# A change to a kernel

A Trainium2 kernel in raw Bass. Each change is traced through the code before it is run; then its result is given, and at the end why.

## The inputs

From the reference program:

~~~python
kernel_name = 'mk_adj_ffn_d2_adj_r2_f9a2c1'
~~~

The reference program's inputs, by name, type and shape:

~~~text
x: float32 [1354, 256]
adj: float32 [1354, 1354]
L0_gnn_weight: float32 [256, 256]
L0_gnn_bias: float32 [256]
L0_ffn_gate_w: float32 [8, 256]
L0_ffn_w1: float32 [8, 256, 128]
L0_ffn_b1: float32 [8, 128]
L0_ffn_w2: float32 [8, 128, 256]
L0_ffn_b2: float32 [8, 256]
L0_ffn_sw1: float32 [256, 256]
L0_ffn_sb1: float32 [256]
L0_ffn_sw2: float32 [256, 256]
L0_ffn_sb2: float32 [256]
L1_gnn_W: float32 [256, 256]
L1_ffn_Wq: float32 [256, 256]
L1_ffn_bq: float32 [256]
L1_ffn_Wk: float32 [256, 256]
L1_ffn_bk: float32 [256]
L1_ffn_Wv: float32 [256, 256]
L1_ffn_bv: float32 [256]
L1_ffn_Wo: float32 [256, 256]
L1_ffn_bo: float32 [256]
L1_ffn_g1: float32 [256]
L1_ffn_beta1: float32 [256]
L1_ffn_g2: float32 [256]
L1_ffn_beta2: float32 [256]
L1_ffn_Wg: float32 [256, 8]
L1_ffn_bg: float32 [8]
L1_ffn_W1: float32 [8, 256, 1024]
L1_ffn_b1: float32 [8, 1024]
L1_ffn_W2: float32 [8, 1024, 256]
L1_ffn_b2: float32 [8, 256]
~~~

## The kernel

This version passes the check below. Parts that the changes do not touch are left out, as marked.

~~~python
import numpy as np
import concourse.bass as bass
from concourse import mybir
from contextlib import ExitStack
F32 = mybir.dt.float32
F32R = mybir.dt.float32r
BF16 = mybir.dt.bfloat16
I32 = mybir.dt.int32
U32 = mybir.dt.uint32
ALU = mybir.AluOpType
ACT = mybir.ActivationFunctionType
AX = mybir.AxisListType
P = 128
R = 1354
D = 256
H2 = D // P
T = (R + P - 1) // P
LAST = R - (T - 1) * P
NC = 3
CW = 452
RW = NC * CW
G = (T + 1) // 2
E0, F0, S0 = 8, 128, 256
HEADS, DH = 8, 32
PAIRS = HEADS // 2
KA = 3 * DH
E1, HID = 8, 1024
FC = HID // P
SLOTS = (R + E1 * (P - 1)) // P
BLOB = 2 * H2 * HID + FC + D
NORM_EPS = 1e-8
LN_EPS = 1e-5
def rows(t):
    return P if t < T - 1 else LAST
def cols(t):
    return slice(t * P, t * P + rows(t))
def chunk(c):
    return slice(c * CW, (c + 1) * CW)
def build(nc, x, adjT, w_gnn, b_gnn, gate_wT, w1, b1T, w2, b2, sw1, sb1T, sw2, sb2, w_gnn1T,
          wq, bqT, wk, bkT, wv, bv, wo, bo, g1, beta1, g2, beta2, wg, bg, blob, out):
    ctx = ExitStack()
    with ctx:
        def sb(name, shape, dt=F32):
            return ctx.enter_context(nc.sbuf_tensor(name, shape, dt))
        def sem(name):
            return ctx.enter_context(nc.semaphore(name))
        ps = ctx.enter_context(nc.psum_tensor("ps", [P, 8, 512], F32))
# ... lines 48 to 50 left out
        xn = sb("xn", [P, T, D])
        xT = sb("xT", [P, H2, RW])
# ... lines 53 to 66 left out
        def sbp(name, shape, dt=F32):
            return phase.enter_context(nc.sbuf_tensor(name, shape, dt))
# ... lines 69 to 75 left out
        NE = 2
# ... lines 77 to 80 left out
        EX = E0 + S0 // F0
# ... lines 82 to 97 left out
        wq_s, wk_s, wv_s, wo_s = (sbp(f"w{n}_s", [P, H2, D]) for n in "qkvo")
        bq_s, bk_s = (sbp(f"b{n}_s", [P, H2]) for n in "qk")
        bv_s, bo_s, g1_s, beta1_s = (sbp(f"{n}_s", [P, D]) for n in ("bv", "bo", "g1", "beta1"))
        pr32 = sbp("pr32", [P, 2, RW])
        hi = [sbp(f"{n}_hi", [P, H2, RW], F32R) for n in "qk"]
        lo = [sbp(f"{n}_lo", [P, H2, RW], F32R) for n in "qk"]
        NA = 3
        aug = [sbp(f"{n}_aug", [KA + 1, NA, 2, RW], F32R) for n in "qk"]
        va = sbp("va", [P, T, D])
        ones32 = sbp("ones32", [P, DH])
        NPT = 2
        pt = sbp("pt", [P, NPT, 2, CW])
        acc = sbp("acc", [P, 2, CW])
        rec = sbp("rec", [2 * DH, CW])
        mxp = sbp("mxp", [P, 2, T, 2])
# ... lines 113 to 116 left out
        wg_s = sbp("wg_s", [P, H2, E1])
# ... lines 118 to 120 left out
        before = sbp("before", [P, P], BF16)
# ... lines 122 to 138 left out
        NW = 4
        TL = 3
# ... lines 141 to 146 left out
        xs_d = nc.dram_tensor("xs_scratch", [SLOTS * P, D], F32).ap()
        ys_d = nc.dram_tensor("ys_scratch", [SLOTS * P, D], F32).ap()
# ... lines 149 to 158 left out
            def __init__(self, n):
                self.n, self.tiles = n, n * T
            def wait_tile(self, eng, t):
                eng.wait_ge(ln_done, self.tiles + t + 1)
        class Turn:
            def __init__(self, n):
                self.n, self.groups, self.half = n, n * G, n * G // 2
            def wait_group(self, eng, g):
                eng.wait_ge(turn_even, self.half + g // 2 + 1)
                if g:
                    eng.wait_ge(turn_odd, self.half + (g + 1) // 2)
# ... lines 170 to 217 left out
        tx3 = Turn(3)
        s_dup = sem("pad_columns_doubled")
        s_pr = sem("projection_ready")
        s_pb = sem("projection_biased")
        s_hi = sem("hi_part_ready")
        s_lo = sem("lo_part_ready")
        s_v = sem("v_projected")
        s_vb = sem("v_biased")
        s_aug = [sem(f"pair_operands_{n}") for n in range(NA)]
        s_s1 = sem("scores_for_max_ready")
        s_mx = sem("score_maxima_ready")
        s_neg = sem("negated_maxima_ready")
        s_mt = sem("maxima_turned")
        s_mc = sem("maxima_copied")
# ... lines 232 to 235 left out
        s_ac = sem("head_outputs_copied")
        s_rc = sem("row_sums_inverted")
        s_cx = sem("head_outputs_normalised")
# ... lines 239 to 243 left out
        s_t = sem("moe_input_ready")
# ... lines 245 to 247 left out
        tx4 = Turn(4)
        s_l1 = sem("moe_logits_ready")
# ... lines 250 to 272 left out
        def ln_std(act, s, eps=LN_EPS):
            act.wait_ge(ln_mean, s.tiles + T)
            act.activation(std[:], mv[:, :, 1], ACT.Sqrt, bias=eps_s[:]).then_inc(ln_dev, 1)
        def ln_steps(v, s, src, dst, before=None):
            for t in range(T + 1):
                if t < T:
                    if before:
                        before(t)
                    v.bn_stats(st[:, t, :], src[:, t, :]).then_inc(ln_stats, 1)
                if t:
                    v.wait_ge(ln_stats, s.tiles + t)
                    v.bn_aggr(mv[:, t - 1, :], st[:, t - 1, :]).then_inc(ln_mean, 1)
            v.wait_ge(ln_dev, s.n + 1)
            v.reciprocal(rstd[:], std[:]).then_inc(ln_inv, 1)
            v.wait_ge(ln_inv, s.n + 1)
            for t in range(T):
                v.tensor_scalar(dst[:, t, :], src[:, t, :], mv[:, t, 0:1], rstd[:, t:t + 1],
                                ALU.subtract, ALU.mult).then_inc(ln_done, 1)
        def turn_pe(pe, s, src, ready, banks, before=0):
            for g in range(G):
                pe.wait_ge(ready, before + min(2 * g + 2, T))
                if g >= len(banks):
                    s.wait_group(pe, g - len(banks))
                b = ps[:, banks[g % len(banks)], :].rearrange("p (k c) -> p k c", k=H2)
                for t in range(2 * g, min(2 * g + 2, T)):
                    for k in range(H2):
                        m = pe.transpose(b[:, k, (t - 2 * g) * P:(t - 2 * g) * P + rows(t)],
                                         src[0:rows(t), t, k * P:(k + 1) * P], ident[0:rows(t), 0:rows(t)])
                m.then_inc(turn_turned, 1)
        def turn_copy(eng, s, dst, banks, odd):
            for g in range(odd, G, 2):
                n = sum(rows(t) for t in range(2 * g, min(2 * g + 2, T)))
                eng.wait_ge(turn_turned, s.groups + g + 1)
                b = ps[:, banks[g % len(banks)], :].rearrange("p (k c) -> p k c", k=H2)
                o = dst[:, :, 2 * g * P:2 * g * P + n]
                if odd:
                    eng.tensor_copy(o, b[:, :, 0:n]).then_inc(turn_odd, 1)
                else:
                    eng.activation(o, b[:, :, 0:n], ACT.Copy).then_inc(turn_even, 1)
        def group(g):
            return range(2 * g, min(2 * g + 2, T))
        def gshape(ap, g):
            return ap.rearrange("p (t d) -> p t d", t=2)[0:rows(2 * g), 0:len(group(g)), :]
        def project(pe, src, wait_group, w, done, banks, freed):
            for g in range(G):
                wait_group(pe, g)
                if g >= len(banks):
                    pe.wait_ge(freed, 2 * (g - len(banks) + 1))
                for t in group(g):
                    for k in range(H2):
                        m = pe.matmul(half(banks[g % len(banks)], t)[0:rows(t), :], src[:, k, cols(t)], w[:, k, :],
                                      start=(k == 0), stop=(k == H2 - 1))
                m.then_inc(done, 1)
        def half(bank, t):
            return ps[:, bank, (t % 2) * D:(t % 2 + 1) * D]
        def route(v):
            v.wait_ge(s_lg, 1)
            v.wait_ge(s_init, 5)
            d = ps[:, 4, 0:E0 * T].rearrange("p (t e) -> p t e", e=E0)
            v.tensor_copy(lg[:, 0:T - 1, :], d[:, 0:T - 1, :])
            v.tensor_copy(lg[0:LAST, T - 1, :], d[0:LAST, T - 1, :]).then_inc(s_r, 1)
            v.wait_ge(s_r, 1)
            v.tensor_reduce(mx[:], lg[:], AX.X, ALU.max).then_inc(s_r, 1)
            v.wait_ge(s_r, 2)
            v.tensor_tensor(lg[:], lg[:], mx[:].unsqueeze(2).to_broadcast([P, T, E0]), ALU.subtract).then_inc(s_r, 1)
            v.wait_ge(s_er, 1)
            v.tensor_reduce(z[:], lg[:], AX.X, ALU.add).then_inc(s_r, 1)
            v.wait_ge(s_r, 4)
            v.reciprocal(z[:], z[:]).then_inc(s_r, 1)
            v.wait_ge(s_r, 5)
            v.tensor_tensor(lg[:], lg[:], z[:].unsqueeze(2).to_broadcast([P, T, E0]), ALU.mult).then_inc(s_r, 1)
            v.wait_ge(s_r, 6)
            for t in range(T):
                v.max(top[:, t, :], lg[:, t, :]).then_inc(s_top, 1)
            for t in range(T):
                v.wait_ge(s_top, t + 1)
                v.max_index(topi[:, t, :], top[:, t, :], lg[:, t, :]).then_inc(s_top, 1)
            v.tensor_reduce(z[:], top[:, :, 0:2], AX.X, ALU.add).then_inc(s_r, 1)
            v.wait_ge(s_r, 7)
            v.tensor_scalar(z[:], z[:], 1e-20, None, ALU.add).then_inc(s_r, 1)
            v.wait_ge(s_r, 8)
            v.reciprocal(z[:], z[:]).then_inc(s_r, 1)
            v.wait_ge(s_r, 9)
            v.tensor_tensor(top[:, :, 0:2], top[:, :, 0:2], z[:].unsqueeze(2).to_broadcast([P, T, 2]), ALU.mult).then_inc(s_r, 1)
            v.wait_ge(s_top, 2 * T)
            v.tensor_copy(topf[:], topi[:, :, 0:2]).then_inc(s_r, 1)
            v.wait_ge(s_r, 11)
            io = iota8[:].unsqueeze(1).to_broadcast([P, T, E0])
            first, second = (topf[:, :, a:a + 1].to_broadcast([P, T, E0]) for a in range(2))
            share1, share2 = (top[:, :, a:a + 1].to_broadcast([P, T, E0]) for a in range(2))
            cw = comb[:, :, 0:E0]
            v.tensor_tensor(cw, io, first, ALU.is_equal).then_inc(s_r, 1)
            v.tensor_tensor(pick[:], io, second, ALU.is_equal).then_inc(s_r, 1)
            v.wait_ge(s_r, 13)
            v.tensor_tensor(cw, cw, share1, ALU.mult).then_inc(s_r, 1)
            v.tensor_tensor(pick[:], pick[:], share2, ALU.mult).then_inc(s_r, 1)
            v.wait_ge(s_r, 15)
            v.tensor_tensor(cw, cw, pick[:], ALU.add).then_inc(s_comb, 1)
            v.wait_ge(s_comb, 1)
        @block.sync
        def _(sp):
# ... lines 374 to 395 left out
            for b_s, b in ((bq_s, bqT), (bk_s, bkT)):
                sp.dma_start(b_s[:], b).then_inc(s_aw, 16)
            for b_s, b in ((bv_s, bv), (bo_s, bo), (g1_s, g1), (beta1_s, beta1)):
                sp.dma_start(b_s[:], b.to_broadcast([P, D])).then_inc(s_aw, 16)
            sp.wait_ge(s_c4, 1)
            sp.dma_start(xs_d.rearrange("(s p) d -> p s d", p=P), zero[:].unsqueeze(1).to_broadcast([P, SLOTS, D])).then_inc(s_zd, 16)
            def pair_operands(p):
                own = slice(p * DH, (p + 1) * DH)
                for src, dst in (((hi[0], hi[0], lo[0]), aug[0]), ((hi[1], lo[1], hi[1]), aug[1])):
                    for r in range(3):
                        sp.dma_start(dst[r * DH:(r + 1) * DH, p % NA, :, :].bitcast(F32), src[r][own, :, :].bitcast(F32))\
                            .then_inc(s_aug[p % NA], 16)
            def maxima_row(n):
                p, h = n // 2, n % 2
                sp.wait_ge(s_mc, n + 1)
                row = aug[0][KA:KA + 1, p % NA, h, :].bitcast(F32)
                sp.dma_start(row[:, 0:(T - 1) * P].rearrange("a (t c) -> a t c", c=P), mT[0:T - 1, h, :].bitcast(F32)).then_inc(s_mr[p % NA], 16)
                sp.dma_start(row[:, (T - 1) * P:RW], mT[T - 1:T, h, 0:RW - (T - 1) * P].bitcast(F32)).then_inc(s_mr[p % NA], 16)
            sp.wait_ge(s_hi, 4)
            sp.wait_ge(s_lo, 4)
            for p in range(NA):
                pair_operands(p)
            for n in range(4):
                maxima_row(n)
            for p in range(NA, PAIRS):
                sp.wait_ge(s_pv, NC * T * (p - NA + 1))
                pair_operands(p)
            for n in range(4, HEADS):
                maxima_row(n)
            sp.wait_ge(s_o, G)
            sp.dma_start(wg_s[:], wg.rearrange("(k p) e -> p k e", p=P)).then_inc(s_ew, 16)
            sp.dma_start(bg_s[:], bg.to_broadcast([P, E1])).then_inc(s_ew, 16)
            sp.dma_start(g2_s[:], g2.to_broadcast([P, D])).then_inc(s_ew, 16)
            sp.dma_start(beta2_s[:], beta2.to_broadcast([P, D])).then_inc(s_ew, 16)
            sp.wait_ge(s_sl, 1)
            def expert(n):
                if n >= NW:
                    sp.wait_ge(s_y, n - NW + 1)
                e = sp.value_load(sloti[0:1, n:n + 1], min_val=0, max_val=E1 - 1)
                sp.dma_start(wexp[:, n % NW, :], blob[bass.ds(e, 1), :, :].rearrange("a p n -> (a p) n")).then_inc(s_w[n % NW], 16)
            for n in range(NW):
                expert(n)
            sp.wait_ge(s_sc, 16 * T)
            for n in range(TL):
                own = slice(n * SLOTS // TL, (n + 1) * SLOTS // TL)
                sp.dma_start(xg[:, own, :], xs_d.rearrange("(s p) d -> p s d", p=P)[:, own, :]).then_inc(s_xg[n], 16)
            for n in range(NW, SLOTS):
                expert(n)
            sp.wait_ge(s_x4, T)
            sp.dma_start(out[0:(T - 1) * P, :].rearrange("(t p) d -> p t d", p=P), xt[:, 0:T - 1, :]).then_inc(s_out, 16)
            sp.dma_start(out[(T - 1) * P:R, :], xt[0:LAST, T - 1, :]).then_inc(s_out, 16)
            sp.wait_ge(s_out, 32)
        @block.gpsimd
        def _(pool):
            pool.memset(xt[:, T - 1, :], 0.0).then_inc(s_pad, 1)
            pool.memset(xT[:, :, R:RW], 0.0).then_inc(s_pad, 1)
            pool.memset(hT[:, :, R:RW], 0.0).then_inc(s_pad, 1)
            pool.memset(adj[:, :, R:RW], 0.0).then_inc(s_pad, 1)
# ... lines 454 to 468 left out
            for t in range(T):
                ln0.wait_tile(pool, t)
                pool.tensor_tensor(xt[0:rows(t), t, :], xt[0:rows(t), t, :], b_gnn_s[0:rows(t), :], ALU.add).then_inc(s_xb, 1)
            for j in range(T - 1):
                pool.wait_ge(s_e, NC * (j + 1))
                if j == 0:
                    pool.tensor_copy(esum[:], ee[:, 0, :]).then_inc(s_es, 1)
                else:
                    pool.wait_ge(s_es, j)
                    pool.tensor_tensor(esum[:], esum[:], ee[:, j % NE, :], ALU.add).then_inc(s_es, 1)
            pool.wait_ge(s_e, NC * T)
            for t in range(T):
                a = adj[0:rows(t), t, cols(t)]
                pool.tensor_tensor(a, a, ident[0:rows(t), 0:rows(t)], ALU.add).then_inc(s_self, 1)
            pool.wait_ge(s_p2, 1)
            pool.wait_ge(s_rl, T)
            pool.memset(ones32[:], 1.0).then_inc(s_c3, 1)
            pool.wait_ge(s_c3, 1)
            pool.memset(aug[1][KA:KA + 1, :, :, :].bitcast(F32), 1.0).then_inc(s_c3, 1)
            pool.wait_ge(s_c3, 2)
            pool.memset(mxp[:, :, T - 1, :], 0.0).then_inc(s_c3, 1)
            pool.wait_ge(s_aw, 16 * 10)
            for t in range(T):
                ln3.wait_tile(pool, t)
                pool.tensor_tensor(ht[:, t, :], xn[:, t, :], bo_s[:], ALU.add).then_inc(s_xo, 1)
            for t in range(T):
                pool.wait_ge(s_gain, t + 1)
                pool.tensor_tensor(xn[:, t, :], xn[:, t, :], beta1_s[:], ALU.add).then_inc(s_t, 1)
            pool.memset(valid[:], 1.0).then_inc(s_c4, 1)
            pool.memset(before[:], 1.0).then_inc(s_c4, 1)
            pool.memset(onesb[:], 1.0).then_inc(s_c4, 1)
            pool.memset(lower[:], 1.0).then_inc(s_c4, 1)
            pool.iota(starts[:], [[P, SLOTS]], base=0, channel_multiplier=0, allow_small_or_imprecise_dtypes=True).then_inc(s_c4, 1)
            pool.wait_ge(s_c4, 5)
            pool.affine_select(out=valid[:], in_=valid[:], compare_op=ALU.is_ge, fill=0.0, base=R - 1, pattern=[[-P, T]],
# ... lines 504 to 509 left out
            pool.wait_ge(s_pos, 1)
            pool.wait_ge(s_t, T)
            for t in range(T):
                pool.indirect_dma_start(xs_d, bass.IndirectOffsetOnAxis(ap=posi[0:rows(t), t:t + 1], axis=0),
                                        xn[0:rows(t), t, :], None).then_inc(s_sc, 16)
            for n in range(SLOTS):
                pool.wait_ge(s_y, n + 1)
                pool.dma_start(ys_d[n * P:(n + 1) * P, :], yg[:, n % 2, :]).then_inc(s_ys[n % 2], 16)
            for q in range(2):
                pool.wait_ge(s_ys[q], 16 * (SLOTS // 2))
            for t in range(T):
                pool.indirect_dma_start(moe[0:rows(t), t, :], None, ys_d,
                                        bass.IndirectOffsetOnAxis(ap=posi[0:rows(t), t:t + 1], axis=0)).then_inc(s_ga2, 16)
            for t in range(T):
                pool.wait_ge(s_gain2, 2 * t + 2)
                pool.tensor_tensor(xt[0:rows(t), t, :], xt[0:rows(t), t, :], ht[0:rows(t), t, :], ALU.add).then_inc(s_x4, 1)
        HB = (4, 5, 6, 7)
        SIMB = (6, 7)
        @block.tensor
        def _(pe):
# ... lines 530 to 534 left out
            def sim(j):
                for c in range(NC):
                    n = NC * j + c
                    if n >= 2:
                        pe.wait_ge(s_exp, n - 1)
                    else:
                        pe.wait_ge(s_ss, T)
                    for k in range(H2):
                        m = pe.matmul(ps[0:rows(j), SIMB[n % 2], 0:CW], hT[:, k, cols(j)], hT[:, k, chunk(c)],
                                      start=(k == 0), stop=(k == H2 - 1))
                    m.then_inc(s_sim, 1)
# ... lines 546 to 571 left out
            def up(e):
                for c in range(NC):
                    if e:
                        pe.wait_ge(s_hid, NC * (e - 1) + c + 1)
                    for k in range(H2):
                        m = pe.matmul(ps[:, c, 0:CW], w1_s[:, e, k, :], xT[:, k, chunk(c)], start=(k == 0), stop=(k == H2 - 1))
                    m.then_inc(s_up, 1)
# ... lines 579 to 611 left out
            def both_copied(eng, g):
                eng.wait_ge(s_ga, 1)
                eng.wait_ge(s_gv, 1)
# ... lines 615 to 622 left out
            pe.wait_ge(s_aw, 16 * 10)
            tx3.wait_group(pe, G - 1)
            pe.wait_ge(s_dup, 1)
            pe.wait_ge(s_rl, T)
            for u, (w_s, k2) in enumerate(((wq_s, 0), (wq_s, 1), (wk_s, 0), (wk_s, 1))):
                if u >= 2:
                    pe.wait_ge(s_pb, u - 1)
                for c in range(NC):
                    for k in range(H2):
                        m = pe.matmul(ps[:, 3 * (u % 2) + c, 0:CW], w_s[:, k, k2 * P:(k2 + 1) * P], xT[:, k, chunk(c)],
                                      start=(k == 0), stop=(k == H2 - 1))
                m.then_inc(s_pr, 1)
            project(pe, xT, tx3.wait_group, wv_s, s_v, (6, 7), s_vb)
            def rows2(i):
                return slice(i * P, min((i + 1) * P, RW))
            def max_scores(u):
                n, i = u // T, u % T
                p, h = n // 2, n % 2
                if i == 0:
                    pe.wait_ge(s_aug[p % NA], 16 * 6 * (p // NA + 1))
                    if n:
                        pe.wait_ge(s_mc, n)
                    else:
                        pe.wait_ge(s_vb, T)
                        pe.wait_ge(s_pb, 4)
                w = rows2(i)
                for c in range(NC):
                    if u and c == 0:
                        pe.wait_ge(s_mx, 2 * (u - 1) + 1)
                    if u and c == 2:
                        pe.wait_ge(s_mx, 2 * u)
                    m = pe.matmul(ps[0:w.stop - w.start, 5 + c, 0:CW], aug[0][0:KA, p % NA, h, w], aug[1][0:KA, p % NA, h, chunk(c)],
                                  start=True, stop=True)
                    if c:
                        m.then_inc(s_s1, 1)
                if i == T - 1:
                    pe.wait_ge(s_neg, n + 1)
                    pe.transpose(ps[0:T, 5, 0:P], nm[:, h, :], ident[:]).then_inc(s_mt, 1)
            def scores(n):
                p, c, k = n // (NC * T), n // T % NC, n % T
                if n % (NC * T) == 0:
                    pe.wait_ge(s_mr[p % NA], 64 * (p // NA + 1))
                    pe.wait_ge(s_c3, 3)
                    if n == 0:
                        pe.wait_ge(s_pb, 4)
                if n >= 2:
                    pe.wait_ge(s_p, n - 1)
                for h in range(2):
                    m = pe.matmul(ps[0:rows(k), 1 + 2 * (n % 2) + h, 0:CW], aug[1][:, p % NA, h, cols(k)], aug[0][:, p % NA, h, chunk(c)],
                                  start=True, stop=True)
                m.then_inc(s_s2, 1)
            def values(n):
                p, k = n // (NC * T), n % T
                pe.wait_ge(s_p, n + 1)
                if k == 0 and n:
                    pe.wait_ge(s_ac, n // T)
                for a in range(4):
                    w = va[0:rows(k), k, (2 * p + a) * DH:(2 * p + a + 1) * DH] if a < 2 else ones32[0:rows(k), :]
                    m = pe.matmul(ps[DH * a:DH * (a + 1), 0, 0:CW], w, pt[0:rows(k), n % NPT, a % 2, :],
                                  start=(k == 0), stop=(k == T - 1))
                m.then_inc(s_pv, 1)
            for u in range(2 * T):
                max_scores(u)
            u, N = 2 * T, PAIRS * NC * T
            scores(0)
            for n in range(N):
                p = n // (NC * T)
                while u < HEADS * T and u < 2 * T * (p + 1) + (n % (NC * T) + 2) * 2 // 3:
                    max_scores(u)
                    u += 1
                if n + 1 < N:
                    scores(n + 1)
                values(n)
            def heads_ready(eng, g):
                eng.wait_ge(s_cx, NC * PAIRS)
            project(pe, cT, heads_ready, wo_s, s_o, (1, 2, 3, 4, 5, 6), s_u)
            turn_pe(pe, tx4, xn, s_t, (0, 1))
            tx4.wait_group(pe, G - 1)
            pe.wait_ge(s_ew, 64)
            pe.wait_ge(s_u, T)
            for t in range(T):
                for k in range(H2):
                    m = pe.matmul(ps[0:rows(t), 4, E1 * t:E1 * (t + 1)], xT[:, k, cols(t)], wg_s[:, k, :],
                                  start=(k == 0), stop=(k == H2 - 1))
            m.then_inc(s_l1, 1)
            pe.wait_ge(s_oh, 1)
            pe.wait_ge(s_c4, 9)
            for t in range(T + 1):
                o = ps[:, 5, E1 * t:E1 * (t + 1)]
                for j in range(t):
                    m = pe.matmul(o, onesb[:], ohb[:, j, :], start=(j == 0), stop=(t == T and j == T - 1))
# ... lines 714 to 716 left out
            def slot_turn(n):
                pe.wait_ge(s_xg[n * TL // SLOTS], 16)
                if n >= 2:
                    pe.wait_ge(s_gc, n - 1)
                for k in range(H2):
                    m = pe.transpose(ps[:, n % 2, k * P:(k + 1) * P], xg[:, n, k * P:(k + 1) * P], ident[:])
                m.then_inc(s_gt, 1)
            def slot_up(n):
                pe.wait_ge(s_w[n % NW], 16 * (n // NW + 1))
                pe.wait_ge(s_gc, n + 1)
                w = wexp[:, n % NW, 0:H2 * HID].rearrange("p (k f) -> p k f", k=H2)
# ... lines 728 to 736 left out
            def slot_down(n):
                if n >= 2:
                    pe.wait_ge(s_y, n - 1)
                w = wexp[:, n % NW, H2 * HID:2 * H2 * HID].rearrange("p (c d) -> p c d", c=FC)
                for f in range(FC):
                    pe.wait_ge(s_fg, FC * n + f + 1)
                    m = pe.matmul(ps[:, 6 + n % 2, 0:D], hid[:, n % 2, f, :], w[:, f, :], start=(f == 0), stop=(f == FC - 1))
                m.then_inc(s_f2, 1)
# ... lines 745 to 754 left out
        def _(act):
# ... lines 756 to 782 left out
            for e in range(EX):
                for c in range(NC):
                    act.wait_ge(s_up, NC * e + c + 1)
                    if e >= 2:
                        act.wait_ge(s_dn, G * (e - 1))
                    act.activation(ee[:, e % 2, chunk(c)], ps[:, c, 0:CW], ACT.Relu, bias=b1_s[:, e:e + 1]).then_inc(s_hid, 1)
            act.wait_ge(s_init, 5)
            act.wait_ge(s_ct, 1)
            for c in range(NC):
                n = min(512, R - 512 * c)
                act.activation(combT[0:E0, 512 * c:512 * c + n], ps[0:E0, c, 0:n], ACT.Copy).then_inc(s_cc, 1)
            act.wait_ge(s_dg, T)
            act.activation(dgs[:], dg[:], ACT.Sqrt).then_inc(s_dgs, 1)
            ln_std(act, ln2)
            act.wait_ge(s_g, 1)
            act.activation(hT[:, 0, :].rearrange("p (c w) -> p c w", c=NC), ps[:, 0:NC, 0:CW], ACT.Copy).then_inc(s_ga, 1)
            act.wait_ge(s_ds, 1)
            for t in range(T):
# ... lines 801 to 809 left out
            for u in range(4):
                act.wait_ge(s_pr, u + 1)
                if u >= 2:
                    act.wait_ge(s_lo, u - 1)
                act.activation(pr32[:, u % 2, :].rearrange("p (c w) -> p c w", c=NC), ps[:, 3 * (u % 2):3 * (u % 2) + 3, 0:CW],
                               ACT.Identity, bias=(bq_s, bk_s)[u // 2][:, u % 2:u % 2 + 1]).then_inc(s_pb, 1)
            N = PAIRS * NC * T
            for n in range(N + 1):
                if n < N:
                    act.wait_ge(s_s2, n + 1)
                    if n >= NPT:
                        act.wait_ge(s_pv, n - NPT + 1)
                    k = n % T
                    b = 1 + 2 * (n % 2)
                    act.activation(pt[0:rows(k), n % NPT, :, :], ps[0:rows(k), b:b + 2, 0:CW], ACT.Exp, scale=DH ** -0.5).then_inc(s_p, 1)
                if n and n % T == 0:
                    m = n // T - 1
                    act.wait_ge(s_pv, n)
                    if m >= 2:
                        act.wait_ge(s_cx, m - 1)
                    act.activation(acc[:, m % 2, :], ps[:, 0, 0:CW], ACT.Copy).then_inc(s_ac, 1)
            ln_std(act, ln4)
            turn_copy(act, tx4, xT, (0, 1), 0)
            for n in range(SLOTS):
                bias = wexp[:, n % NW, 2 * H2 * HID:2 * H2 * HID + FC]
                for f in range(FC):
                    if f % (FC // 2) == 0:
                        act.wait_ge(s_f1, 2 * n + f // (FC // 2) + 1)
                        if n >= 2:
# ... lines 839 to 843 left out
        def _(v):
# ... lines 845 to 847 left out
            v.wait_ge(s_nm, 1)
            v.tensor_scalar(norm[:], norm[:], NORM_EPS, None, ALU.max).then_inc(s_rn, 1)
            v.wait_ge(s_rn, 1)
            v.reciprocal(rnorm[:], norm[:]).then_inc(s_rn, 1)
            v.wait_ge(s_rn, 2)
            for t in range(T):
                v.tensor_scalar(hn[:, t, :], ht[:, t, :], rnorm[:, t:t + 1], None, ALU.mult).then_inc(s_hn, 1)
            turn_copy(v, th, hT, (0, 1, 2, 3), 1)
            for j in range(T):
                if j < 3:
                    v.wait_ge(s_adj[j >= 2], 16 * (T - 2) if j >= 2 else 32)
                if j >= NE:
                    v.wait_ge(s_agg, j - NE + 1)
# ... lines 861 to 878 left out
            for e in range(EX):
                for g in range(G):
                    v.wait_ge(s_dn, G * e + g + 1)
                    for t in group(g):
                        if e:
                            v.wait_ge(s_x2, T * (e - 1) + t + 1)
                        v.scalar_tensor_tensor(out=xt[0:rows(t), t, :], in0=half(4 + (G * e + g) % 4, t)[0:rows(t), :],
                                               scalar=comb[0:rows(t), t, e:e + 1], in1=xt[0:rows(t), t, :],
                                               op0=ALU.mult, op1=ALU.add).then_inc(s_x2, 1)
            v.wait_ge(s_self, T)
            for t in range(T):
                v.tensor_tensor_reduce(hn[0:rows(t), t, 0:rows(t)], adj[0:rows(t), t, cols(t)], ident[0:rows(t), 0:rows(t)],
                                       1.0, 0.0, ALU.mult, ALU.add, dg[0:rows(t), t:t + 1]).then_inc(s_dg, 1)
            ln_steps(v, ln2, xt, xn, before=lambda t: v.wait_ge(s_x2, T * (EX - 1) + t + 1))
            v.wait_ge(s_dgs, 1)
            v.reciprocal(dscale[:], dgs[:]).then_inc(s_ds, 1)
            v.wait_ge(s_g, 1)
            v.tensor_copy(hT[:, 1, :].rearrange("p (c w) -> p c w", c=NC), ps[:, NC:2 * NC, 0:CW]).then_inc(s_gv, 1)
            for t in range(T):
                v.wait_ge(s_rl, t + 1)
                v.tensor_tensor(xt[0:rows(t), t, :], xt[0:rows(t), t, :], hn[0:rows(t), t, :], ALU.add).then_inc(s_x3, 1)
            ln_steps(v, ln3, xt, xn, before=lambda t: v.wait_ge(s_x3, t + 1))
            turn_copy(v, tx3, xT, (6, 7), 1)
            v.wait_ge(turn_odd, tx3.half + G // 2)
            v.tensor_copy(xT[:, :, R:RW], xT[:, :, R - 1:R].to_broadcast([P, H2, RW - R])).then_inc(s_dup, 1)
            for u in range(4):
                v.wait_ge(s_pb, u + 1)
                v.tensor_copy(hi[u // 2][:, u % 2, :], pr32[:, u % 2, :]).then_inc(s_hi, 1)
                v.wait_ge(s_hi, u + 1)
                v.tensor_tensor(lo[u // 2][:, u % 2, :], pr32[:, u % 2, :], hi[u // 2][:, u % 2, :].bitcast(F32), ALU.subtract)\
                    .then_inc(s_lo, 1)
            for t in range(T):
                v.wait_ge(s_v, t // 2 + 1)
                v.tensor_tensor(va[0:rows(t), t, :], half(6 + t // 2 % 2, t)[0:rows(t), :], bv_s[0:rows(t), :], ALU.add).then_inc(s_vb, 1)
            def maxima(u):
                n, i = u // T, u % T
                w = min((i + 1) * P, RW) - i * P
                if u == 0:
                    v.wait_ge(s_c3, 3)
                if i == 0 and n >= 2:
                    v.wait_ge(s_neg, n - 1)
                v.wait_ge(s_s1, 2 * u + 1)
                v.tensor_reduce(mxp[0:w, n % 2, i, 0:1], ps[0:w, 5:7, 0:CW], AX.XY, ALU.max).then_inc(s_mx, 1)
                v.wait_ge(s_s1, 2 * u + 2)
                v.tensor_reduce(mxp[0:w, n % 2, i, 1:2], ps[0:w, 7, 0:CW], AX.X, ALU.max).then_inc(s_mx, 1)
                if i == T - 1:
                    v.wait_ge(s_mx, 2 * u + 2)
                    if n >= 2:
                        v.wait_ge(s_mt, n - 1)
                    v.tensor_reduce(nm[:, n % 2, :], mxp[:, n % 2, :, :], AX.X, ALU.max, negate=True).then_inc(s_neg, 1)
                    v.wait_ge(s_mt, n + 1)
                    if n >= 2:
                        q = n // 2 - 1
                        v.wait_ge(s_mr[q % NA], 64 * (q // NA + 1))
                    v.tensor_copy(mT[:, n % 2, :], ps[0:T, 5, 0:P]).then_inc(s_mc, 1)
            def normalise(m):
                p, c = m // NC, m % NC
                v.wait_ge(s_ac, m + 1)
                if m:
                    v.wait_ge(s_cx, m)
                v.reciprocal(rec[:], acc[2 * DH:4 * DH, m % 2, :]).then_inc(s_rc, 1)
                v.wait_ge(s_rc, m + 1)
                o = p % 2 * 2 * DH
                v.tensor_tensor(cT[o:o + 2 * DH, p // 2, chunk(c)], acc[0:2 * DH, m % 2, :], rec[:], ALU.mult).then_inc(s_cx, 1)
            for u in range(2 * T):
                maxima(u)
            u, N = 2 * T, PAIRS * NC * T
            for n in range(N):
                p = n // (NC * T)
                while u < HEADS * T and u < 2 * T * (p + 1) + (n % (NC * T) + 2) * 2 // 3:
                    maxima(u)
                    u += 1
                if n % T == 2 and n > T:
                    normalise(n // T - 1)
            normalise(N // T - 1)
            def add_attention(t):
                if t % 2 == 0:
                    v.wait_ge(s_o, t // 2 + 1)
                    v.wait_ge(s_xo, T)
                v.tensor_tensor(ht[0:rows(t), t, :], half(1 + t // 2, t)[0:rows(t), :], ht[0:rows(t), t, :], ALU.add).then_inc(s_u, 1)
                v.wait_ge(s_u, t + 1)
            ln_steps(v, ln4, ht, xn, before=add_attention)
            for t in range(T):
                ln4.wait_tile(v, t)
                v.tensor_tensor(xn[:, t, :], xn[:, t, :], g1_s[:], ALU.mult).then_inc(s_gain, 1)
            turn_copy(v, tx4, xT, (0, 1), 1)
            v.wait_ge(s_l1, 1)
            v.wait_ge(s_ew, 64)
            d = ps[:, 4, 0:E1 * T].rearrange("p (t e) -> p t e", e=E1)
            v.tensor_tensor(lg[:, 0:T - 1, :], d[:, 0:T - 1, :], bg_s[:].unsqueeze(1).to_broadcast([P, T - 1, E1]), ALU.add).then_inc(s_k, 1)
            v.tensor_tensor(lg[0:LAST, T - 1, :], d[0:LAST, T - 1, :], bg_s[0:LAST, :], ALU.add).then_inc(s_k, 1)
            v.wait_ge(s_k, 2)
            for t in range(T):
                v.max(top[:, t, :], lg[:, t, :]).then_inc(s_k2, 1)
            for t in range(T):
                v.wait_ge(s_k2, t + 1)
# ... lines 975 to 981 left out
            v.wait_ge(s_k, 4)
            v.tensor_tensor(oh[:], oh[:], valid[:].unsqueeze(2).to_broadcast([P, T, E1]), ALU.mult).then_inc(s_k, 1)
            v.wait_ge(s_k, 5)
            v.tensor_copy(ohb[:], oh[:]).then_inc(s_oh, 1)
            v.wait_ge(s_rank, 1)
            v.tensor_copy(rank[:], ps[:, 5, 0:E1 * (T + 1)].rearrange("p (t e) -> p t e", e=E1)).then_inc(s_k, 1)
            v.wait_ge(s_k, 6)
            v.tensor_scalar(cnt[:], rank[:, T, :], float(P - 1), None, ALU.add).then_inc(s_k, 1)
            v.wait_ge(s_k, 7)
            v.tensor_scalar(cnt[:], cnt[:], 7, 7, ALU.arith_shift_right, ALU.logical_shift_left).then_inc(s_k, 1)
# ... lines 992 to 1025 left out
            def add_moe(t):
                v.wait_ge(s_ga2, 16 * T)
                v.tensor_tensor(ht[0:rows(t), t, :], moe[0:rows(t), t, :], xn[0:rows(t), t, :], ALU.add).then_inc(s_u2, 1)
                v.wait_ge(s_u2, t + 1)
# ... lines 1030 to 1055 left out
def kernel(**inputs):
    import concourse.bacc as bacc
    from concourse.bass_utils import run_bass_kernel_spmd
    nc = bacc.Bacc("TRN2", target_bir_lowering=False, num_devices=1)
    arrays, args = {}, []
    for name, a in layout({k: np.asarray(v) for k, v in inputs.items()}).items():
        arrays[f"in_{name}"] = a
        args.append(nc.dram_tensor(f"in_{name}", a.shape, mybir.dt.from_np(a.dtype), kind="ExternalInput").ap())
    args.append(nc.dram_tensor("out_x", (R, D), F32, kind="ExternalOutput").ap())
    build(nc, *args)
    r = run_bass_kernel_spmd(nc, [arrays], core_ids=[0])
    return r.results[0]["out_x"]
~~~

## The check

Each version is built for the chip and then run in the instruction-level simulator with its race detector on. The run must end, and the outputs must be finite and agree with the reference within bounds. A version can fail by a data race, a semaphore race, a deadlock, NaN or inf, wrong values, a read of memory that it has not written, or a refusal by the build. The simulator fills memory that was never written with NaN and refuses most reads of bytes that still belong to an earlier tile.

## Change 1, to the kernel above

~~~diff
--- before.py
+++ after.py
@@ -222,6 +222,7 @@
         s_hi = sem("hi_part_ready")
         s_lo = sem("lo_part_ready")
         s_v = sem("v_projected")
+        s_vc = sem("v_copied")
         s_vb = sem("v_biased")
         s_aug = [sem(f"pair_operands_{n}") for n in range(NA)]
         s_s1 = sem("scores_for_max_ready")
@@ -288,7 +289,7 @@
             for t in range(T):
                 v.tensor_scalar(dst[:, t, :], src[:, t, :], mv[:, t, 0:1], rstd[:, t:t + 1],
                                 ALU.subtract, ALU.mult).then_inc(ln_done, 1)
-        def turn_pe(pe, s, src, ready, banks, before=0):
+        def turn_pe(pe, s, src, ready, banks, before=0, after=None):
             for g in range(G):
                 pe.wait_ge(ready, before + min(2 * g + 2, T))
                 if g >= len(banks):
@@ -299,6 +300,8 @@
                         m = pe.transpose(b[:, k, (t - 2 * g) * P:(t - 2 * g) * P + rows(t)],
                                          src[0:rows(t), t, k * P:(k + 1) * P], ident[0:rows(t), 0:rows(t)])
                 m.then_inc(turn_turned, 1)
+                if after:
+                    after(g)
         def turn_copy(eng, s, dst, banks, odd):
             for g in range(odd, G, 2):
                 n = sum(rows(t) for t in range(2 * g, min(2 * g + 2, T)))
@@ -313,11 +316,11 @@
             return range(2 * g, min(2 * g + 2, T))
         def gshape(ap, g):
             return ap.rearrange("p (t d) -> p t d", t=2)[0:rows(2 * g), 0:len(group(g)), :]
-        def project(pe, src, wait_group, w, done, banks, freed):
+        def project(pe, src, wait_group, w, done, banks, freed, per=2):
             for g in range(G):
                 wait_group(pe, g)
                 if g >= len(banks):
-                    pe.wait_ge(freed, 2 * (g - len(banks) + 1))
+                    pe.wait_ge(freed, per * (g - len(banks) + 1))
                 for t in group(g):
                     for k in range(H2):
                         m = pe.matmul(half(banks[g % len(banks)], t)[0:rows(t), :], src[:, k, cols(t)], w[:, k, :],
@@ -325,6 +328,11 @@
                 m.then_inc(done, 1)
         def half(bank, t):
             return ps[:, bank, (t % 2) * D:(t % 2 + 1) * D]
+        STEPS = PAIRS * NC * T
+        HALVES = 2 * (NC * T - 4)
+        def max_item(q):
+            p, r = q // (2 * NC * T), q % (2 * NC * T)
+            return [(2 * T * (p + 1) + k // 2, k % 2) for k in range(4 * T) if p + 1 < PAIRS and k * HALVES // (4 * T) == r]
         def route(v):
             v.wait_ge(s_lg, 1)
             v.wait_ge(s_init, 5)
@@ -399,11 +407,12 @@
                 sp.dma_start(b_s[:], b.to_broadcast([P, D])).then_inc(s_aw, 16)
             sp.wait_ge(s_c4, 1)
             sp.dma_start(xs_d.rearrange("(s p) d -> p s d", p=P), zero[:].unsqueeze(1).to_broadcast([P, SLOTS, D])).then_inc(s_zd, 16)
-            def pair_operands(p):
+            def pair_operands(p, which=(0, 1)):
                 own = slice(p * DH, (p + 1) * DH)
-                for src, dst in (((hi[0], hi[0], lo[0]), aug[0]), ((hi[1], lo[1], hi[1]), aug[1])):
+                for a in which:
+                    src = ((hi[0], hi[0], lo[0]), (hi[1], lo[1], hi[1]))[a]
                     for r in range(3):
-                        sp.dma_start(dst[r * DH:(r + 1) * DH, p % NA, :, :].bitcast(F32), src[r][own, :, :].bitcast(F32))\
+                        sp.dma_start(aug[a][r * DH:(r + 1) * DH, p % NA, :, :].bitcast(F32), src[r][own, :, :].bitcast(F32))\
                             .then_inc(s_aug[p % NA], 16)
             def maxima_row(n):
                 p, h = n // 2, n % 2
@@ -411,9 +420,11 @@
                 row = aug[0][KA:KA + 1, p % NA, h, :].bitcast(F32)
                 sp.dma_start(row[:, 0:(T - 1) * P].rearrange("a (t c) -> a t c", c=P), mT[0:T - 1, h, :].bitcast(F32)).then_inc(s_mr[p % NA], 16)
                 sp.dma_start(row[:, (T - 1) * P:RW], mT[T - 1:T, h, 0:RW - (T - 1) * P].bitcast(F32)).then_inc(s_mr[p % NA], 16)
-            sp.wait_ge(s_hi, 4)
-            sp.wait_ge(s_lo, 4)
-            for p in range(NA):
+            for a in range(2):
+                sp.wait_ge(s_hi, 2 * (a + 1))
+                sp.wait_ge(s_lo, 2 * (a + 1))
+                pair_operands(0, (a,))
+            for p in range(1, NA):
                 pair_operands(p)
             for n in range(4):
                 maxima_row(n)
@@ -433,13 +444,14 @@
                     sp.wait_ge(s_y, n - NW + 1)
                 e = sp.value_load(sloti[0:1, n:n + 1], min_val=0, max_val=E1 - 1)
                 sp.dma_start(wexp[:, n % NW, :], blob[bass.ds(e, 1), :, :].rearrange("a p n -> (a p) n")).then_inc(s_w[n % NW], 16)
-            for n in range(NW):
-                expert(n)
+            expert(0)
             sp.wait_ge(s_sc, 16 * T)
             for n in range(TL):
                 own = slice(n * SLOTS // TL, (n + 1) * SLOTS // TL)
                 sp.dma_start(xg[:, own, :], xs_d.rearrange("(s p) d -> p s d", p=P)[:, own, :]).then_inc(s_xg[n], 16)
-            for n in range(NW, SLOTS):
+                if n == 0:
+                    expert(1)
+            for n in range(2, SLOTS):
                 expert(n)
             sp.wait_ge(s_x4, T)
             sp.dma_start(out[0:(T - 1) * P, :].rearrange("(t p) d -> p t d", p=P), xt[:, 0:T - 1, :]).then_inc(s_out, 16)
@@ -491,6 +503,9 @@
             for t in range(T):
                 ln3.wait_tile(pool, t)
                 pool.tensor_tensor(ht[:, t, :], xn[:, t, :], bo_s[:], ALU.add).then_inc(s_xo, 1)
+            for t in range(T):
+                pool.wait_ge(s_vc, t // 2 + 1)
+                pool.tensor_tensor(va[0:rows(t), t, :], va[0:rows(t), t, :], bv_s[0:rows(t), :], ALU.add).then_inc(s_vb, 1)
             for t in range(T):
                 pool.wait_ge(s_gain, t + 1)
                 pool.tensor_tensor(xn[:, t, :], xn[:, t, :], beta1_s[:], ALU.add).then_inc(s_t, 1)
@@ -632,30 +647,27 @@
                         m = pe.matmul(ps[:, 3 * (u % 2) + c, 0:CW], w_s[:, k, k2 * P:(k2 + 1) * P], xT[:, k, chunk(c)],
                                       start=(k == 0), stop=(k == H2 - 1))
                 m.then_inc(s_pr, 1)
-            project(pe, xT, tx3.wait_group, wv_s, s_v, (6, 7), s_vb)
+            project(pe, xT, tx3.wait_group, wv_s, s_v, (6, 7), s_vc, 1)
             def rows2(i):
                 return slice(i * P, min((i + 1) * P, RW))
-            def max_scores(u):
+            def max_scores(u, part):
                 n, i = u // T, u % T
                 p, h = n // 2, n % 2
-                if i == 0:
+                if i == 0 and part == 0:
                     pe.wait_ge(s_aug[p % NA], 16 * 6 * (p // NA + 1))
                     if n:
                         pe.wait_ge(s_mc, n)
                     else:
-                        pe.wait_ge(s_vb, T)
+                        pe.wait_ge(s_vc, G)
                         pe.wait_ge(s_pb, 4)
                 w = rows2(i)
-                for c in range(NC):
-                    if u and c == 0:
-                        pe.wait_ge(s_mx, 2 * (u - 1) + 1)
-                    if u and c == 2:
-                        pe.wait_ge(s_mx, 2 * u)
+                if u:
+                    pe.wait_ge(s_mx, 2 * (u - 1) + part + 1)
+                for c in ((0, 1), (2,))[part]:
                     m = pe.matmul(ps[0:w.stop - w.start, 5 + c, 0:CW], aug[0][0:KA, p % NA, h, w], aug[1][0:KA, p % NA, h, chunk(c)],
                                   start=True, stop=True)
-                    if c:
-                        m.then_inc(s_s1, 1)
-                if i == T - 1:
+                m.then_inc(s_s1, 1)
+                if i == T - 1 and part == 1:
                     pe.wait_ge(s_neg, n + 1)
                     pe.transpose(ps[0:T, 5, 0:P], nm[:, h, :], ident[:]).then_inc(s_mt, 1)
             def scores(n):
@@ -673,6 +685,8 @@
                 m.then_inc(s_s2, 1)
             def values(n):
                 p, k = n // (NC * T), n % T
+                if n == 0:
+                    pe.wait_ge(s_vb, T)
                 pe.wait_ge(s_p, n + 1)
                 if k == 0 and n:
                     pe.wait_ge(s_ac, n // T)
@@ -682,29 +696,32 @@
                                   start=(k == 0), stop=(k == T - 1))
                 m.then_inc(s_pv, 1)
             for u in range(2 * T):
-                max_scores(u)
-            u, N = 2 * T, PAIRS * NC * T
+                max_scores(u, 0)
+                max_scores(u, 1)
             scores(0)
-            for n in range(N):
-                p = n // (NC * T)
-                while u < HEADS * T and u < 2 * T * (p + 1) + (n % (NC * T) + 2) * 2 // 3:
-                    max_scores(u)
-                    u += 1
-                if n + 1 < N:
+            for n in range(STEPS):
+                if n + 1 < STEPS:
                     scores(n + 1)
+                for item in max_item(2 * n):
+                    max_scores(*item)
                 values(n)
+                for item in max_item(2 * n + 1):
+                    max_scores(*item)
             def heads_ready(eng, g):
                 eng.wait_ge(s_cx, NC * PAIRS)
             project(pe, cT, heads_ready, wo_s, s_o, (1, 2, 3, 4, 5, 6), s_u)
-            turn_pe(pe, tx4, xn, s_t, (0, 1))
-            tx4.wait_group(pe, G - 1)
+            def gate(g):
+                tx4.wait_group(pe, g)
+                for t in group(g):
+                    for k in range(H2):
+                        m = pe.matmul(ps[0:rows(t), 4, E1 * t:E1 * (t + 1)], xT[:, k, cols(t)], wg_s[:, k, :],
+                                      start=(k == 0), stop=(k == H2 - 1))
+                if g == G - 1:
+                    m.then_inc(s_l1, 1)
             pe.wait_ge(s_ew, 64)
             pe.wait_ge(s_u, T)
-            for t in range(T):
-                for k in range(H2):
-                    m = pe.matmul(ps[0:rows(t), 4, E1 * t:E1 * (t + 1)], xT[:, k, cols(t)], wg_s[:, k, :],
-                                  start=(k == 0), stop=(k == H2 - 1))
-            m.then_inc(s_l1, 1)
+            turn_pe(pe, tx4, xn, s_t, (0, 1, 2, 3), after=lambda g: gate(g - 1) if g else None)
+            gate(G - 1)
             pe.wait_ge(s_oh, 1)
             pe.wait_ge(s_c4, 9)
             for t in range(T + 1):
@@ -813,9 +830,11 @@
                     act.wait_ge(s_lo, u - 1)
                 act.activation(pr32[:, u % 2, :].rearrange("p (c w) -> p c w", c=NC), ps[:, 3 * (u % 2):3 * (u % 2) + 3, 0:CW],
                                ACT.Identity, bias=(bq_s, bk_s)[u // 2][:, u % 2:u % 2 + 1]).then_inc(s_pb, 1)
-            N = PAIRS * NC * T
-            for n in range(N + 1):
-                if n < N:
+            for g in range(G):
+                act.wait_ge(s_v, g + 1)
+                act.activation(va[0:rows(2 * g), 2 * g:2 * g + len(group(g)), :], gshape(ps[:, 6 + g % 2, :], g), ACT.Copy).then_inc(s_vc, 1)
+            for n in range(STEPS + 1):
+                if n < STEPS:
                     act.wait_ge(s_s2, n + 1)
                     if n >= NPT:
                         act.wait_ge(s_pv, n - NPT + 1)
@@ -829,7 +848,7 @@
                         act.wait_ge(s_cx, m - 1)
                     act.activation(acc[:, m % 2, :], ps[:, 0, 0:CW], ACT.Copy).then_inc(s_ac, 1)
             ln_std(act, ln4)
-            turn_copy(act, tx4, xT, (0, 1), 0)
+            turn_copy(act, tx4, xT, (0, 1, 2, 3), 0)
             for n in range(SLOTS):
                 bias = wexp[:, n % NW, 2 * H2 * HID:2 * H2 * HID + FC]
                 for f in range(FC):
@@ -907,19 +926,17 @@
                 v.wait_ge(s_hi, u + 1)
                 v.tensor_tensor(lo[u // 2][:, u % 2, :], pr32[:, u % 2, :], hi[u // 2][:, u % 2, :].bitcast(F32), ALU.subtract)\
                     .then_inc(s_lo, 1)
-            for t in range(T):
-                v.wait_ge(s_v, t // 2 + 1)
-                v.tensor_tensor(va[0:rows(t), t, :], half(6 + t // 2 % 2, t)[0:rows(t), :], bv_s[0:rows(t), :], ALU.add).then_inc(s_vb, 1)
-            def maxima(u):
+            def maxima(u, part):
                 n, i = u // T, u % T
                 w = min((i + 1) * P, RW) - i * P
-                if u == 0:
+                if u == 0 and part == 0:
                     v.wait_ge(s_c3, 3)
-                if i == 0 and n >= 2:
+                if i == 0 and part == 0 and n >= 2:
                     v.wait_ge(s_neg, n - 1)
-                v.wait_ge(s_s1, 2 * u + 1)
-                v.tensor_reduce(mxp[0:w, n % 2, i, 0:1], ps[0:w, 5:7, 0:CW], AX.XY, ALU.max).then_inc(s_mx, 1)
-                v.wait_ge(s_s1, 2 * u + 2)
+                v.wait_ge(s_s1, 2 * u + part + 1)
+                if part == 0:
+                    v.tensor_reduce(mxp[0:w, n % 2, i, 0:1], ps[0:w, 5:7, 0:CW], AX.XY, ALU.max).then_inc(s_mx, 1)
+                    return
                 v.tensor_reduce(mxp[0:w, n % 2, i, 1:2], ps[0:w, 7, 0:CW], AX.X, ALU.max).then_inc(s_mx, 1)
                 if i == T - 1:
                     v.wait_ge(s_mx, 2 * u + 2)
@@ -931,26 +948,33 @@
                         q = n // 2 - 1
                         v.wait_ge(s_mr[q % NA], 64 * (q // NA + 1))
                     v.tensor_copy(mT[:, n % 2, :], ps[0:T, 5, 0:P]).then_inc(s_mc, 1)
+            NR = 4
+            def invert(m, r):
+                own = slice(r * CW // NR, (r + 1) * CW // NR)
+                if r == 0:
+                    v.wait_ge(s_ac, m + 1)
+                    if m:
+                        v.wait_ge(s_cx, m)
+                v.reciprocal(rec[:, own], acc[2 * DH:4 * DH, m % 2, own]).then_inc(s_rc, 1)
             def normalise(m):
                 p, c = m // NC, m % NC
-                v.wait_ge(s_ac, m + 1)
-                if m:
-                    v.wait_ge(s_cx, m)
-                v.reciprocal(rec[:], acc[2 * DH:4 * DH, m % 2, :]).then_inc(s_rc, 1)
-                v.wait_ge(s_rc, m + 1)
+                v.wait_ge(s_rc, NR * (m + 1))
                 o = p % 2 * 2 * DH
                 v.tensor_tensor(cT[o:o + 2 * DH, p // 2, chunk(c)], acc[0:2 * DH, m % 2, :], rec[:], ALU.mult).then_inc(s_cx, 1)
             for u in range(2 * T):
-                maxima(u)
-            u, N = 2 * T, PAIRS * NC * T
-            for n in range(N):
-                p = n // (NC * T)
-                while u < HEADS * T and u < 2 * T * (p + 1) + (n % (NC * T) + 2) * 2 // 3:
-                    maxima(u)
-                    u += 1
-                if n % T == 2 and n > T:
+                maxima(u, 0)
+                maxima(u, 1)
+            for n in range(STEPS):
+                for q in (2 * n, 2 * n + 1):
+                    for item in max_item(q):
+                        maxima(*item)
+                if n >= T and 1 <= n % T <= NR:
+                    invert(n // T - 1, n % T - 1)
+                if n >= T and n % T == NR + 1:
                     normalise(n // T - 1)
-            normalise(N // T - 1)
+            for r in range(NR):
+                invert(STEPS // T - 1, r)
+            normalise(STEPS // T - 1)
             def add_attention(t):
                 if t % 2 == 0:
                     v.wait_ge(s_o, t // 2 + 1)
@@ -961,7 +985,7 @@
             for t in range(T):
                 ln4.wait_tile(v, t)
                 v.tensor_tensor(xn[:, t, :], xn[:, t, :], g1_s[:], ALU.mult).then_inc(s_gain, 1)
-            turn_copy(v, tx4, xT, (0, 1), 1)
+            turn_copy(v, tx4, xT, (0, 1, 2, 3), 1)
             v.wait_ge(s_l1, 1)
             v.wait_ge(s_ew, 64)
             d = ps[:, 4, 0:E1 * T].rearrange("p (t e) -> p t e", e=E1)
~~~

### Trace

1. The diff in order.
- New semaphore `s_vc`.
- `turn_pe` gains `after(g)`; `project` gains `per`.
- `STEPS`, `HALVES`, `max_item` replace the `while u` schedule.
- SP: `pair_operands(p, which)`; pair 0 is loaded in two parts after `s_hi`/`s_lo` at 2 and 4.
- SP: expert order becomes 0, xg part 0, 1, xg parts 1 and 2, then 2 to 17.
- Pool: adds `bv_s` into `va` in place, after `s_vc`, incrementing `s_vb`.
- PE: `project` for v is freed by `s_vc`; `max_scores(u, part)` on banks 5, 6 / 7; `values(0)` waits `s_vb`; scores, maxima and values are interleaved anew.
- PE: `gate(g)` (bank 4) moves inside `turn_pe`, whose banks become 0 to 3.
- ACT: copies banks 6/7 to `va`; its tx4 copies use the tuple of four banks, of which they read 0 and 2.
- DVE: loses the v bias; `maxima(u, part)`; the reciprocal is split into four `invert` pieces.

2. Constants: T = 11, LAST = 74, G = 6, NC·T = 33, STEPS = 132, HALVES = 58, 4T = 44, SLOTS = 18. Does `max_item` lose or repeat a half? The test is `k * 58 // 44 == r`. The step exceeds 1, so r is distinct for each k: k=0 gives 0, k=1 gives 1, k=22 gives 29, k=43 gives 2494//44 = 56. All are below 66, so each pair emits 44 halves in order, from (22(p+1),0) to (22(p+1)+21,1). The last falls at step 33p+28. For p=3 the list is empty. Every half is issued once, on PE and DVE alike.

3. v projection. PE g=0,1 fill banks 6,7; at g=2 it waits `s_vc` ≥ 1, at g=5 ≥ 4. ACT waits `s_v` g+1, and copies `gshape(ps[:, 6 + g % 2, :], g)`: [128,2,256] for g=0..4, [74,1,256] for g=5, matching `va[0:rows(2*g), 2*g:2*g+len(group(g)), :]`. g=2's wait of 1 is the copy of group 0, the right bank. ACT reads PSUM legally, and Pool touches only `va` and `bv_s` in SBUF, as the Trainium skill's ban on GpSimd in PSUM requires.

4. Who orders `va`? ACT writes, `s_vc`, Pool waits `t // 2 + 1`, so t=10 waits 6. Pool has waited `s_aw` 160 for `bv_s`. PE `values(0)` waits `s_vb` 11, the full count. Can Pool be blocked before it? Its predecessor loop needs only ln3, which PE's projection already needs through tx3. Pool's increments of `s_c3` come earlier still. No cycle. Could ACT write `va` over an earlier phase's live bytes? `s_v` follows PE's waits on `s_dup`, `s_rl` and tx3; DVE's `s_dup` follows `v.wait_ge(s_self, T)`, so Pool's adj writes are behind it too. The visible users are ordered.

5. Banks 6, 7 next go to `max_scores(0,0)`. It waits `s_vc` 6 and `s_pb` 4, so ACT has read all six groups and bank 5 is drained. DVE no longer reads these banks before maxima.

6. `max_scores` waits. Part 0 of u waits `s_mx` 2(u-1)+1 and writes banks 5, 6; part 1 waits 2u and writes 7. DVE's reads of u-1 are counts 2(u-1)+1 and 2u. Each part increments `s_s1` once (after c=1, after c=2), so DVE's `2*u+part+1` matches. The Trainium skill states that matmuls complete in program order, so c=0 is covered by c=1's increment. The head-end transpose into bank 5 follows `s_neg`; the next head waits `s_mc` n before writing bank 5.

7. Operands. SP loads aug[0] of pair 0 once `s_hi`, `s_lo` reach 2: u=0,1 fill hi[0], lo[0]. Aug[1] needs 4. Six DMAs give 96, and PE waits the full 96, never an intermediate value. Pair 3 reuses slot 0 after `s_pv` 33, by which time pair 0's scores and values are done; its reload reaches 192, which PE waits for in step 66. No shared-count ambiguity, since the second batch starts after the first was waited out.

8. Deadlock in the interleave. PE per n: scores(n+1), items 2n, values(n), items 2n+1. DVE: items 2n and 2n+1, then invert or normalise. At n=12 DVE's `invert(0,0)` waits `s_ac` 1; ACT gives it at iteration 11 after exp(11) (scores(11), issued in step 10) and `s_pv` 11, i.e. values(10). All precede PE's items of step 13, the first that could wait for DVE past the invert. In general invert at n needs values(T·⌊n/T⌋-1), earlier than PE's step n. `values(11)` waits `s_ac` 1, which does not need DVE. For m=2 ACT waits `s_cx` 1 at iteration 33; normalise(0) stands at n=16. No cycle.

9. Pair boundary: scores(33) is issued in step 32 and waits `s_mr[1]` 64, rows 2 and 3, from `s_mc` 4 at step 28. DVE after step 28 has nothing that needs step 33 until n=34. For heads 6, 7 DVE waits `s_mr[2]`, fed by rows 4, 5, after SP's wait for `s_pv` 33, long met. Closed.

10. Split reciprocal. Pieces 0:113, 113:226, 226:339, 339:452 cover `rec`. `invert(m,0)` waits `s_ac` m+1 and `s_cx` m, so the former reader of `rec` has finished; normalise waits `s_rc` 4(m+1). Pieces run at n%11 = 1..4, the product at 5, for m=0..10; the tail does m=11. ACT's overwrite of acc slot m%2 waits `s_cx` m-1, meaning normalise(m-2) and its inverts are over. The DVE read-after-write on `rec` has its semaphore, which the Trainium skill says DRAIN does not replace.

11. tx4 and the gate. `s_u` 11 now precedes `turn_pe`, so banks 1 to 6 of the output projection are drained before transposes to 1..3 and gate to 4. Neither `s_u` nor `s_ew` depends on tx4. Group 4 reuses bank 0 after `wait_group(0)`, group 5 bank 1 after group 1; ACT and DVE use the same tuple, so groups 0,2,4 read banks 0,2,0 and 1,3,5 read 1,3,1.
gate(g) waits even ≥ 12+g//2+1 and odd ≥ 12+(g+1)//2, which covers group g: g=2 needs 14 and 13; g=5 needs 15 and 15. It reads only `cols(t)` of finished groups while later copies write other columns. Each t is a complete start/stop pair before the next `first_mm` in bank 4, so no open sum is lost. `s_l1` is raised once, after gate(5), which also proves banks 0..3 drained before the slot code.

12. Experts. expert(0) and (1) touch slots 0,1; 2 and 3 fresh slots; n=4 onward wait `s_y` n-3. Scatter (`s_sc`) depends on Pool and `s_pos`, not on `s_w`. Each `s_w[n % NW]` sees the same sequence as before. `slot_up` is partly left out, but its printed `s_w` wait is unaffected.

13. No fault was found. The riskiest new access is Pool's in-place bias on `va` between ACT and PE, closed by `pe.wait_ge(s_vb, T)` in `values(0)`; next is the gate's early read of `xT`, closed by `tx4.wait_group(pe, g)`. Remaining doubt lies in left-out lines. The forecast is a pass.

Verdict before the run: it passes the check (chance of passing: 92 in 100).

### Result

The version passed the check.

## Why change 1 passed

A near version deadlocked:

~~~text
DeadlockException: Deadlock detected!
simulate(): machine quiescent with 18 timeline(s) still parked — deadlock:
  core 0 I-131: parked on SemWait { wait: SyncWait { sync_type: semaphore, id: 171, ant_name: Some("maxima_copied"), wait_mode: sem_ge_imm, wait_value: Some(4), wait_reg: None }, receive_overhead_ns: 0 }
  core 0 I-2283: parked on SemWait { wait: SyncWait { sync_type: semaphore, id: 173, ant_name: Some("maxima_row_1"), wait_mode: sem_ge_imm, wait_value: Some(64), wait_reg: None }, receive_overhead_ns: 12 }
[cut]
~~~

From that version to this one:

~~~diff
--- before.py
+++ after.py
@@ -330,7 +330,8 @@
             return ps[:, bank, (t % 2) * D:(t % 2 + 1) * D]
         STEPS = PAIRS * NC * T
+        HALVES = 2 * (NC * T - 4)
         def max_item(q):
             p, r = q // (2 * NC * T), q % (2 * NC * T)
-            return [(2 * T * (p + 1) + r // 3, r % 3)] if p + 1 < PAIRS and r % 3 < 2 else []
+            return [(2 * T * (p + 1) + k // 2, k % 2) for k in range(4 * T) if p + 1 < PAIRS and k * HALVES // (4 * T) == r]
         def route(v):
             v.wait_ge(s_lg, 1)
~~~

The passing version could most easily break at the pair boundary. PE is in-order, and in step 32 it issues `scores(n + 1)`, here `scores(33)`, before `for item in max_item(2 * n)`. That call waits `s_mr[1]` at 64, that is rows 2 and 3. Row 3 needs `s_mc` 4, which follows the transpose at the end of `max_scores(43, 1)`.

The line `HALVES = 2 * (NC * T - 4)` is 58, so the last half (k = 43) falls at r = 56, step 28, four steps before that wait.

In the near version `r // 3, r % 3` places half (43, 1) at r = 64, the even item of step 32, after `scores(33)`. PE then waits for a row whose maxima it has not yet issued. The message agrees: one instruction is parked on `maxima_copied` 4, likely SP in `maxima_row(3)`, and another on `maxima_row_1` 64, likely PE in `scores(33)`. The rule comes from the code, namely issue order on one queue and the waits; the message confirms the two semaphores.

The trace in hindsight. The forecast was right. Step 9 decided it, resting on step 2: `s_mc` 4 is reached at step 28, and `scores(33)` is issued in step 32. Recounted, 43·58 // 44 = 56, the halves number 44, four maxima-row DMAs give 64, and invert(2, 0) first runs at n = 34. One sentence of step 9 is false, without harm: DVE first needs PE's step 33 at n = 33, not n = 34, because `max_item(66)` is half (44, 0); `invert(2, 0)` itself needs only `scores(33)` and `values(32)`, both of step 32. Step 5 is loose: bank 7 is written by `max_scores(0, 1)`, after the same waits, and DVE still reads bank 7 before the v projection, in `turn_copy(v, tx3, xT, (6, 7), 1)`, which `tx3.wait_group(pe, G - 1)` orders. Step 8 examined the other interleave waits, and its counts also hold. The pass settles, for the simulator, the `va` hand-over, the gate's reads of `xT` and the expert order; it settles nothing about the chip. Steps 12 and 13 leave doubt in left-out lines.

To carry over. When work for the next stage is spread over the steps of the current one, compute the step of its last item. Check that the item precedes, in the same engine's issue order, the first wait on what it produces, counting any call issued one step ahead.
